# Reordering of the per-step schedules of the tensor, vector and GpSimd engines in the decoder-layer attention pipeline

A Trainium2 kernel in raw Bass, reviewed for correctness before it was run.

## The reference

~~~python
import numpy as np
import jax
import jax.numpy as jnp
def _softmax(x, axis=-1):
    return jax.nn.softmax(x, axis=axis)
def _gelu(x):
    return jax.nn.gelu(x, approximate=True)
def _silu(x):
    return jax.nn.silu(x)
def _sigmoid(x):
    return jax.nn.sigmoid(x)
def _layernorm(x, axis=-1, eps=1e-05):
    m = jnp.mean(x, axis=axis, keepdims=True)
    v = jnp.var(x, axis=axis, keepdims=True)
    return (x - m) / jnp.sqrt(v + eps)
def _scatter_add(tgt, idx, src, axis=0):
    return tgt.at[idx].add(src)
def _segment_sum(src, seg, n):
    return jax.ops.segment_sum(src, seg, n)
kernel_name = 'mk_decoder_postln_d1_seqx_r8_c02a98'
def setup_inputs(seed: int=0):
    np.random.seed(seed)
    _w = jnp.asarray
    def _rec_inputs():
        import jax
        import jax.numpy as jnp
        _rk = jax.random.key(seed)
        x = 7.22e-05 + 1 * jax.random.normal(jax.random.fold_in(_rk, 1), (16, 128, 256), jnp.float32)
        _lenS = 128 - jax.random.randint(jax.random.fold_in(_rk, 7), (16,), 0, max(1, 128 // 4) + 1, jnp.int32)
        _lenS2 = 128 - jax.random.randint(jax.random.fold_in(_rk, 8), (16,), 0, max(1, 128 // 4) + 1, jnp.int32)
        _ctx_2048P = jax.random.normal(jax.random.fold_in(_rk, 11), (16, 16, 256), jnp.float32)
        _ctx_2048c = jax.random.dirichlet(jax.random.fold_in(_rk, 511), 0.3 * jnp.ones((16,), jnp.float32), (16, 128))
        _ctx_2048t = jnp.einsum('bsk,bkd->bsd', _ctx_2048c, _ctx_2048P)
        _ctx_2048t = _ctx_2048t * jax.lax.rsqrt(jnp.mean(jnp.square(_ctx_2048t)) + 1e-12) * 0.953939
        ctx_2048 = 4.13588e-05 + 0.999923 * (_ctx_2048t + 0.3 * jax.random.normal(jax.random.fold_in(_rk, 611), (16, 128, 256), jnp.float32))
        _validS = jnp.arange(128)[None, :] < _lenS[:, None]
        _validS2 = jnp.arange(128)[None, :] < _lenS2[:, None]
        _causal = jnp.tril(jnp.ones((128, 128), dtype=bool))
        mask_SxS2_bc0 = jnp.logical_not(jnp.broadcast_to(_validS2[0:1, :], (128, 128)))
        mask_BxS2_bk0 = jnp.logical_not(jnp.broadcast_to(_validS2[:, :], (16, 128)))
        return (x, ctx_2048, mask_SxS2_bc0, mask_BxS2_bk0)
    x, ctx_2048, mask_SxS2_bc0, mask_BxS2_bk0 = _rec_inputs()
    def _L0_attn_setup():
        import jax, jax.numpy as jnp
        import numpy as np
        B, S, H = (1, 256, 256)
        N_HEADS = 16
        Q_LORA = 192
        KV_LORA = 64
        D_ROPE = 64
        D_NOPE = 128
        D_V = 128
        Q_HEAD_DIM = D_NOPE + D_ROPE
        ROPE_THETA = 10000.0
        EPS = 1e-06
        def _rmsnorm(x, w, eps=EPS):
            var = jnp.mean(jnp.square(x), axis=-1, keepdims=True)
            return x * jax.lax.rsqrt(var + eps) * w
        def _rope_tables(seq_len, dim, theta):
            inv_freq = 1.0 / theta ** (jnp.arange(0, dim, 2, dtype=jnp.float32) / dim)
            t = jnp.arange(seq_len, dtype=jnp.float32)
            freqs = jnp.outer(t, inv_freq)
            emb = jnp.concatenate([freqs, freqs], axis=-1)
            return (jnp.cos(emb), jnp.sin(emb))
        def _apply_rope(x, cos, sin):
            half = x.shape[-1] // 2
            x1, x2 = (x[..., :half], x[..., half:])
            rot = jnp.concatenate([-x2, x1], axis=-1)
            return x * cos + rot * sin
        key = jax.random.key(seed)
        ks = jax.random.split(key, 8)
        s = lambda fan_in: 1.0 / np.sqrt(fan_in)
        return {'x': jax.random.normal(ks[0], (B, S, H), jnp.float32), 'wq_a': jax.random.normal(ks[1], (H, Q_LORA), jnp.float32) * s(H), 'q_a_ln_w': jnp.ones((Q_LORA,), jnp.float32), 'wq_b': jax.random.normal(ks[2], (Q_LORA, N_HEADS * Q_HEAD_DIM), jnp.float32) * s(Q_LORA), 'wkv_a': jax.random.normal(ks[3], (H, KV_LORA + D_ROPE), jnp.float32) * s(H), 'kv_a_ln_w': jnp.ones((KV_LORA,), jnp.float32), 'wkv_b': jax.random.normal(ks[4], (KV_LORA, N_HEADS * (D_NOPE + D_V)), jnp.float32) * s(KV_LORA), 'wo': jax.random.normal(ks[5], (N_HEADS * D_V, H), jnp.float32) * s(N_HEADS * D_V)}
    _L0_attn_all = _L0_attn_setup()
    _L0_attn_in = {k: v for k, v in _L0_attn_all.items() if k in ('wq_a', 'q_a_ln_w', 'wq_b', 'wkv_a', 'kv_a_ln_w', 'wkv_b', 'wo')}
    del _L0_attn_all
    def _L0_xattn_setup():
        import jax, jax.numpy as jnp
        import numpy as np
        B, LQ, LKV = (4, 128, 128)
        HID, H, G = (256, 32, 8)
        HD = HID // H
        HPG = H // G
        key = jax.random.key(seed)
        ks = jax.random.split(key, 10)
        s = 0.02
        inp = {'X': jax.random.normal(ks[0], (B, LQ, HID), jnp.float32), 'encoder_output': jax.random.normal(ks[1], (B, LKV, HID), jnp.float32), 'causal_mask': jnp.triu(jnp.ones((LQ, LKV), bool), 1), 'padding_mask': jnp.zeros((B, LKV), bool).at[B // 2:, LKV - LKV // 4:].set(True), 'Wq': jax.random.normal(ks[2], (HID, HID), jnp.float32) * s, 'bq': jnp.zeros((HID,), jnp.float32), 'Wk': jax.random.normal(ks[3], (G * HD, HID), jnp.float32) * s, 'bk': jnp.zeros((G * HD,), jnp.float32), 'Wv': jax.random.normal(ks[4], (G * HD, HID), jnp.float32) * s, 'bv': jnp.zeros((G * HD,), jnp.float32), 'Wo': jax.random.normal(ks[5], (HID, HID), jnp.float32) * s, 'bo': jnp.zeros((HID,), jnp.float32)}
        return inp
    _L0_xattn_all = _L0_xattn_setup()
    _L0_xattn_in = {k: v for k, v in _L0_xattn_all.items() if k in ('Wq', 'bq', 'Wk', 'bk', 'Wv', 'bv', 'Wo', 'bo')}
    del _L0_xattn_all
    def _L0_ffn_setup():
        import jax, jax.numpy as jnp
        import numpy as np
        NUM_EXPERTS = 8
        TOP_K = 2
        key = jax.random.key(seed)
        k1, k2, k3, k4 = jax.random.split(key, 4)
        B, T, C, E, D = (4, 256, 256, NUM_EXPERTS, 256)
        scale = 0.02
        return {'x': jax.random.normal(k1, (B, T, C), dtype=jnp.float32), 'w_router': jax.random.normal(k2, (C, E), dtype=jnp.float32) * scale, 'w_fc': jax.random.normal(k3, (E, C, D), dtype=jnp.float32) * scale, 'w_proj': jax.random.normal(k4, (E, D, C), dtype=jnp.float32) * scale}
    _L0_ffn_all = _L0_ffn_setup()
    _L0_ffn_in = {k: v for k, v in _L0_ffn_all.items() if k in ('w_router', 'w_fc', 'w_proj')}
    del _L0_ffn_all
    return {'x': x, 'ctx_2048': ctx_2048, 'mask_SxS2_bc0': mask_SxS2_bc0, 'mask_BxS2_bk0': mask_BxS2_bk0, 'L0_attn_wq_a': _L0_attn_in['wq_a'], 'L0_attn_q_a_ln_w': _L0_attn_in['q_a_ln_w'], 'L0_attn_wq_b': _L0_attn_in['wq_b'], 'L0_attn_wkv_a': _L0_attn_in['wkv_a'], 'L0_attn_kv_a_ln_w': _L0_attn_in['kv_a_ln_w'], 'L0_attn_wkv_b': _L0_attn_in['wkv_b'], 'L0_attn_wo': _L0_attn_in['wo'], 'L0_xattn_Wq': _L0_xattn_in['Wq'], 'L0_xattn_bq': _L0_xattn_in['bq'], 'L0_xattn_Wk': _L0_xattn_in['Wk'], 'L0_xattn_bk': _L0_xattn_in['bk'], 'L0_xattn_Wv': _L0_xattn_in['Wv'], 'L0_xattn_bv': _L0_xattn_in['bv'], 'L0_xattn_Wo': _L0_xattn_in['Wo'], 'L0_xattn_bo': _L0_xattn_in['bo'], 'L0_ffn_w_router': _L0_ffn_in['w_router'], 'L0_ffn_w_fc': _L0_ffn_in['w_fc'], 'L0_ffn_w_proj': _L0_ffn_in['w_proj']}
def reference(x, ctx_2048, mask_SxS2_bc0, mask_BxS2_bk0, L0_attn_wq_a, L0_attn_q_a_ln_w, L0_attn_wq_b, L0_attn_wkv_a, L0_attn_kv_a_ln_w, L0_attn_wkv_b, L0_attn_wo, L0_xattn_Wq, L0_xattn_bq, L0_xattn_Wk, L0_xattn_bk, L0_xattn_Wv, L0_xattn_bv, L0_xattn_Wo, L0_xattn_bo, L0_ffn_w_router, L0_ffn_w_fc, L0_ffn_w_proj):
    import jax
    import jax.numpy as jnp
    def _L0_attn_ref(x, wq_a, q_a_ln_w, wq_b, wkv_a, kv_a_ln_w, wkv_b, wo):
        import jax, jax.numpy as jnp
        import numpy as np
        B, S, H = (1, 256, 256)
        N_HEADS = 16
        Q_LORA = 192
        KV_LORA = 64
        D_ROPE = 64
        D_NOPE = 128
        D_V = 128
        Q_HEAD_DIM = D_NOPE + D_ROPE
        ROPE_THETA = 10000.0
        EPS = 1e-06
        def _rmsnorm(x, w, eps=EPS):
            var = jnp.mean(jnp.square(x), axis=-1, keepdims=True)
            return x * jax.lax.rsqrt(var + eps) * w
        def _rope_tables(seq_len, dim, theta):
            inv_freq = 1.0 / theta ** (jnp.arange(0, dim, 2, dtype=jnp.float32) / dim)
            t = jnp.arange(seq_len, dtype=jnp.float32)
            freqs = jnp.outer(t, inv_freq)
            emb = jnp.concatenate([freqs, freqs], axis=-1)
            return (jnp.cos(emb), jnp.sin(emb))
        def _apply_rope(x, cos, sin):
            half = x.shape[-1] // 2
            x1, x2 = (x[..., :half], x[..., half:])
            rot = jnp.concatenate([-x2, x1], axis=-1)
            return x * cos + rot * sin
        b, s, _ = x.shape
        softmax_scale = Q_HEAD_DIM ** (-0.5)
        q = _rmsnorm(x @ wq_a, q_a_ln_w) @ wq_b
        q = q.reshape(b, s, N_HEADS, Q_HEAD_DIM)
        q_nope, q_pe = (q[..., :D_NOPE], q[..., D_NOPE:])
        ckv = x @ wkv_a
        compressed_kv, k_pe = (ckv[..., :KV_LORA], ckv[..., KV_LORA:])
        kv = _rmsnorm(compressed_kv, kv_a_ln_w) @ wkv_b
        kv = kv.reshape(b, s, N_HEADS, D_NOPE + D_V)
        k_nope, v = (kv[..., :D_NOPE], kv[..., D_NOPE:])
        cos, sin = _rope_tables(s, D_ROPE, ROPE_THETA)
        q_pe = _apply_rope(q_pe, cos[None, :, None, :], sin[None, :, None, :])
        k_pe = _apply_rope(k_pe, cos[None, :, :], sin[None, :, :])
        k_pe = jnp.broadcast_to(k_pe[:, :, None, :], (b, s, N_HEADS, D_ROPE))
        qf = jnp.concatenate([q_nope, q_pe], axis=-1)
        kf = jnp.concatenate([k_nope, k_pe], axis=-1)
        scores = jnp.einsum('bqhd,bkhd->bhqk', qf, kf) * softmax_scale
        causal = jnp.tril(jnp.ones((s, s), bool))
        scores = jnp.where(causal[None, None], scores, jnp.finfo(scores.dtype).min)
        attn = jax.nn.softmax(scores, axis=-1)
        out = jnp.einsum('bhqk,bkhd->bqhd', attn, v)
        return out.reshape(b, s, N_HEADS * D_V) @ wo
    def _L0_xattn_ref(X, encoder_output, causal_mask, padding_mask, Wq, bq, Wk, bk, Wv, bv, Wo, bo):
        import jax, jax.numpy as jnp
        import numpy as np
        B, LQ, LKV = (4, 128, 128)
        HID, H, G = (256, 32, 8)
        HD = HID // H
        HPG = H // G
        b = X.shape[0]
        q = X @ Wq.T + bq
        k = encoder_output @ Wk.T + bk
        v = encoder_output @ Wv.T + bv
        q = q.reshape(b, LQ, G, HPG, HD).transpose(0, 2, 3, 1, 4)
        k = k.reshape(b, LKV, G, HD).transpose(0, 2, 1, 3)
        v = v.reshape(b, LKV, G, HD).transpose(0, 2, 1, 3)
        scores = jnp.einsum('bgrqd,bgkd->bgrqk', q, k) / jnp.sqrt(jnp.float32(HD))
        scores = jnp.where(causal_mask[None, None, None, :, :], -jnp.inf, scores)
        scores = jnp.where(padding_mask[:, None, None, None, :], -jnp.inf, scores)
        w = jax.nn.softmax(scores, axis=-1)
        out = jnp.einsum('bgrqk,bgkd->bgrqd', w, v)
        out = out.reshape(b, H, LQ, HD).transpose(0, 2, 1, 3).reshape(b, LQ, HID)
        return out @ Wo.T + bo
    def _L0_ffn_ref(x, w_router, w_fc, w_proj):
        import jax, jax.numpy as jnp
        import numpy as np
        NUM_EXPERTS = 8
        TOP_K = 2
        B, T, C = x.shape
        E = w_fc.shape[0]
        x_flat = x.reshape(-1, C)
        N = x_flat.shape[0]
        router_logits = x_flat @ w_router
        top_vals, top_idx = jax.lax.top_k(router_logits, TOP_K)
        probs = jax.nn.softmax(top_vals, axis=-1)
        rows = jnp.arange(N)[:, None]
        w_tok = jnp.zeros((N, E), dtype=x.dtype).at[rows, top_idx].add(probs)
        h = jnp.einsum('nc,ecd->ned', x_flat, w_fc)
        h = jnp.square(jax.nn.relu(h))
        y = jnp.einsum('ned,edc->nec', h, w_proj)
        out = jnp.einsum('nec,ne->nc', y, w_tok)
        return out.reshape(B, T, C)
    x = _layernorm(x + _L0_attn_ref(x, L0_attn_wq_a, L0_attn_q_a_ln_w, L0_attn_wq_b, L0_attn_wkv_a, L0_attn_kv_a_ln_w, L0_attn_wkv_b, L0_attn_wo), axis=-1)
    x = _layernorm(x + _L0_xattn_ref(x, ctx_2048, mask_SxS2_bc0, mask_BxS2_bk0, L0_xattn_Wq, L0_xattn_bq, L0_xattn_Wk, L0_xattn_bk, L0_xattn_Wv, L0_xattn_bv, L0_xattn_Wo, L0_xattn_bo), axis=-1)
    x = _layernorm(x + _L0_ffn_ref(x, L0_ffn_w_router, L0_ffn_w_fc, L0_ffn_w_proj), axis=-1)
    return x
_drawn_inputs = setup_inputs
def setup_inputs(seed=0):
    import zlib
    import numpy as np
    out = dict(_drawn_inputs(seed))
    spreads = {'L0_attn_q_a_ln_w': (1.0, 0.2),
     'L0_attn_kv_a_ln_w': (1.0, 0.2),
     'L0_xattn_bq': (0.0, 0.8),
     'L0_xattn_bk': (0.0, 0.8),
     'L0_xattn_bv': (0.0, 0.1),
     'L0_xattn_bo': (0.0, 0.1)}
    factors = {'L0_xattn_Wq': 8.0, 'L0_xattn_Wk': 8.0}
    for name, (base, spread) in spreads.items():
        noise = np.random.default_rng([zlib.crc32(name.encode()), seed]).standard_normal(out[name].shape)
        drawn = base * np.exp(spread * noise) if base else spread * noise
        out[name] = jnp.asarray(drawn.astype(out[name].dtype))
    for name, factor in factors.items():
        out[name] = (out[name] * factor).astype(out[name].dtype)
    return out
~~~

## The kernel before

This version passed the check below.

Parts that the change does not touch are left out, as marked.

~~~python
from contextlib import ExitStack
import numpy as np
import concourse.bass as bass
from concourse import mybir
F32 = mybir.dt.float32
F32R = mybir.dt.float32r
BF16 = mybir.dt.bfloat16
U8 = mybir.dt.uint8
U32 = mybir.dt.uint32
ALU = mybir.AluOpType
ACT = mybir.ActivationFunctionType
AX = mybir.AxisListType
B, S, D = 16, 128, 256
KT_D = D // 128
H, QL, KL, DR, DN, DV = 16, 192, 64, 64, 128, 128
QB = QL - 128
HC = 4
NCA = H // HC
XH, G, HD = 32, 8, 8
NCX = XH // HC
HALF = G // 2
SLOT = HALF * HD
E, TOPK = 8, 2
TC = 4
NCH = B // TC
NPX = 4
BIG = 1e30
MLA_SCALE = float((DN + DR) ** -0.5)
XAT_SCALE = float(HD ** -0.5)
RMS_EPS, LN_EPS = 1e-6, 1e-5
def decoder_layer(nc, io):
    with ExitStack() as ctx:
        def sb(name, shape, dt=F32):
            return ctx.enter_context(nc.sbuf_tensor(name, shape, dt))
        def ps(name):
            return ctx.enter_context(nc.psum_tensor(name, [128, 512], F32))
        def sem(name):
            return ctx.enter_context(nc.semaphore(name))
        def f32(t):
            return t.bitcast(F32)
        x2_hbm = nc.dram_tensor("x2_hbm", (B, S, D), F32).ap()
# ... lines 42 to 54 left out
        with nc.sbuf_tensor("stage1", [128, 4096], F32) as stage1:
# ... lines 56 to 62 left out
        with nc.sbuf_tensor("WQh", [128, 2, H, 128], F32R) as WQh:
# ... lines 64 to 68 left out
        VO = sb("VO", [128, H // 2, D])
# ... lines 70 to 96 left out
        KT = sb("KT", [128, 128])
# ... lines 98 to 100 left out
        QT = sb("QT", [128, HC * 128])
# ... lines 102 to 122 left out
        QX = sb("QX", [128, NCX, 128], F32R)
        KX = sb("KX", [128, 2, HALF, 128], F32R)
# ... lines 125 to 141 left out
        def loaded(name, shape, dt=F32):
            return setup_only.enter_context(nc.sbuf_tensor(name, shape, dt))
# ... lines 144 to 271 left out
        def freed(eng, s, i, per, k):
            have(eng, s, i - 1, per, k)
        def mla_chunk(j, c):
            return j + c // NCA, c % NCA
        def xat_chunk(x, c):
            return x + c // NCX, c % NCX
        def pipeline(eng, step):
# ... lines 279 to 306 left out
        LOOP_FROM = 4
        N_CONST, N_LO = 12, 4
        F_V, F_LN, F_AC = 13, 3 * TC, TC * E
        n_setup = 18
        SETUP = 16 * n_setup
# ... lines 312 to 375 left out
        def _(pe):
# ... lines 377 to 409 left out
            def mla_latents_T(i):
# ... lines 411 to 415 left out
                pe.transpose(qb[:, 256:384], kvn[:], ident[:]).then_inc(p_aT, 1)
            def mla_query(i, n):
                if n == 0:
                    have(pe, a_aT, i, 3, 3)
# ... lines 420 to 475 left out
            def xat_qkv(i):
# ... lines 477 to 484 left out
                last.then_inc(q_qkv, 1)
            def xat_keys_T(i):
                have(pe, b_ar, i, 2, 2)
                have(pe, g_ar, i, 2, 1)
                for k in range(2):
                    last = pe.transpose(mb[:, k * 128:(k + 1) * 128],
                                        karr[:, k].rearrange("p a b c -> p (a b c)"), ident[:])
                last.then_inc(q_kT, 1)
            def xat_queries_T(i, half):
                have(pe, g_ar, i, 2, 2)
                if half == 0:
                    have(pe, w_kx, i, 2, 2)
                else:
                    have(pe, b_qx, i, 2, 1)
                for r in range(HC):
                    last = pe.transpose(mb[:, r * 128:(r + 1) * 128],
                                        qarr[:, half * HC + r].rearrange("p a b -> p (a b)"), ident[:])
                last.then_inc(q_qx, 1)
            def xat_scores(i, n):
                if n == 0:
                    have(pe, w_kx, i, 2, 2)
                    freed(pe, w_ms, i, NCX, NCX)
                else:
                    have(pe, w_ms, i, NCX, n)
                if n % HC == 0:
                    have(pe, b_qx, i, 2, n // HC + 1)
                pe.matmul(sx[0][:], QX[:, n, :], KX[:, n // HC].rearrange("p g s -> p (g s)"), start=True, stop=True)\
                  .then_inc(q_s, 1)
            def xat_probs_T(i, n):
                have(pe, b_ex, i, NCX, n + 1)
                if n == 0:
                    freed(pe, b_pT, i, NCX, NCX)
                else:
                    have(pe, b_pT, i, NCX, n)
                for j in range(HC):
                    last = pe.transpose(sx[1][:, j * 128:(j + 1) * 128], Px[:, n % NPX, j * 128:(j + 1) * 128], ident[:])
                last.then_inc(q_pT, 1)
            def xat_values(i, n):
                have(pe, b_pT, i, NCX, n + 1)
                if n == 0:
                    have(pe, g_vx, i, 1, 1)
                    freed(pe, w_o, i, 3, 3)
                for j in range(HC):
                    c = (n * HC + j) * (HD + 1)
                    last = pe.matmul(xo[:, c:c + HD + 1], PTx[:, n % 2, j * 128:(j + 1) * 128],
                                     vx[:, (n // HC) * HALF + j, :], start=True, stop=True)
                last.then_inc(q_pv, 1)
            def xat_out_T(i):
                have(pe, w_o, i, 3, 3)
                have(pe, b_qx, i + 1, 2, 2)
                for k in range(KT_D):
                    last = pe.transpose(mb[:, k * 128:(k + 1) * 128],
                                        Ox[:, k * 16:(k + 1) * 16, :].rearrange("p h c -> p (h c)"), ident[:])
                last.then_inc(q_oT, 1)
            def xat_project(i):
                have(pe, b_oT, i, 1, 1)
                have(pe, w_oT, i, 1, 1)
                terms = []
                for k in range(KT_D):
                    terms += [(OTxh[:, k, :], xwh[:, k, 384:640]), (OTxh[:, k, :], xwl[:, k, 384:640]),
                              (OTxl[:, k, :], xwh[:, k, 384:640])]
                split_matmul(mb[:, 0:D], terms).then_inc(q_y, 1)
            def piece(x, c):
                late = c + 3 == NCX + 1
                if c + 3 != NCX and not late and there(xat_chunk(x, c + 3)[0]): xat_scores(*xat_chunk(x, c + 3))
                if there(xat_chunk(x, c + 1)[0]): xat_probs_T(*xat_chunk(x, c + 1))
                if there(x): xat_values(x, c)
                if late and there(x + 1): xat_scores(x + 1, 1)
            def step(j):
                for n in range(NCA):
                    if phase_b_begins(j, n): prepare_T(0)
                    if n == 0 and there(j - 1): mla_project(j - 1)
                    if n < 2: piece(j - 2, 2 * n)
                    if there(mla_chunk(j, n + 1)[0]): mla_scores(*mla_chunk(j, n + 1))
                    if n == 2 and there(j + 1): mla_latents_T(j + 1)
                    if n == NCA - 1 and there(j - 1): xat_scores(j - 1, 0)
                    if n >= 2: piece(j - 2, 2 * n)
                    if n == 2 and there(j - 1): xat_keys_T(j - 1)
                    if n == 0 and there(j - 3): xat_out_T(j - 3)
                    if n == 1 and there(j - 1): xat_x_T(j - 1)
                    if n == 3 and there(j - 1): xat_queries_T(j - 1, 1)
                    if there(mla_chunk(j, n + 2)[0]): mla_query(*mla_chunk(j, n + 2))
                    if there(j): mla_values(j, n)
                    piece(j - 2, 2 * n + 1)
                    if n == 0 and there(j - 3): xat_project(j - 3)
                    if n == 1 and there(j - 1): xat_qkv(j - 1)
                    if there(j): mla_out_T(j, n)
                    if there(mla_chunk(j, n + 2)[0]): mla_query_T(*mla_chunk(j, n + 2))
                    if there(mla_chunk(j, n + 1)[0]): mla_probs_T(*mla_chunk(j, n + 1))
                    if n == 0 and there(j + 1): mla_latents(j + 1)
                    if n == 2 and there(j - 1): xat_queries_T(j - 1, 0)
                    if phase_b_begins(j, n): route(0)
                    for e in early_expert(j, n): expert(0, e)
            def prepare_T(c):
                pe.wait_ge(f_ld, c * 16 + 16)
                if isinstance(c, int) and c == 0:
                    pe.wait_ge(a_pT, B * NCA)
                    pe.wait_ge(wf_ok, 2)
                elif isinstance(c, int) and c == 1:
                    pe.wait_ge(b_pT, B * NCX)
                for k in range(KT_D):
                    bank = (sa if isinstance(c, int) and c == 0 else sx)[k]
                    for t in range(TC):
                        last = pe.transpose(bank[:, t * 128:(t + 1) * 128], x2c[:, t, k * 128:(k + 1) * 128], ident[:])
                    last.then_inc(f_T, 1)
            def route(c):
                pe.wait_ge(f_ev, c * KT_D + KT_D)
                if isinstance(c, int) and c == 0:
                    pe.wait_ge(v_qT, B * NCA)
                elif isinstance(c, int) and c == 1:
                    pe.wait_ge(w_l2, B * 3)
                bank = qb if isinstance(c, int) and c == 0 else mb
                for t in range(TC):
                    last = split_matmul(bank[:, t * E:(t + 1) * E],
                                        [(x2T[:, k, t * 128:(t + 1) * 128], wr[:, k, :]) for k in range(KT_D)])
                last.then_inc(f_lg, 1)
            def hidden(c, e):
                if e == 0:
                    pe.wait_ge(f_lo, c * KT_D + KT_D)
                for m in range(2):
                    earlier(pe, f_r, c, 2 * E, 2 * (e - 1) + m + 1)
                    terms = []
                    for k in range(KT_D):
                        w = slice(m * 128, (m + 1) * 128)
                        terms += [(wfch[:, k, e, w], x2Th[:, k, :]), (wfcl[:, k, e, w], x2Th[:, k, :]),
                                  (wfch[:, k, e, w], x2Tl[:, k, :])]
                    split_matmul(sa[m][:], terms).then_inc(f_h, 1)
            def project(c, e):
                if isinstance(c, int) and (c, e) == (0, 0):
                    pe.wait_ge(f_v, 1)
                    pe.wait_ge(v_l1, B * 3)
                pe.wait_ge(f_sq, c * (2 * E) + (2 * e + 2))
                for q in range(2):
                    earlier(pe, f_ac, c, F_AC, (e - 1) * TC + 2 * q + 2)
                    for u in range(2):
                        t = 2 * q + u
                        last = split_matmul((qb, ob)[q][:, u * D:(u + 1) * D],
                                            [(h2[:, e % 2, k, t * 128:(t + 1) * 128], wpj[:, e, k, :]) for k in range(KT_D)])
                    last.then_inc(f_y, 1)
            def expert(c, e):
                if e == 0:
                    if not first(c): project(c - 1, E - 1)
                    hidden(c, 0)
                else:
                    hidden(c, e)
                    project(c, e - 1)
                if e == prepare_at(c) and not final(c): prepare_T(c + 1)
                if e == route_at(c) and not final(c): route(c + 1)
# ... lines 633 to 636 left out
        def _(act):
# ... lines 638 to 720 left out
            def step(j):
                for n in range(NCA):
                    if phase_b_begins(j, n): prepare_T(0)
                    if n == 2 and there(j + 1): mla_latents_take(j + 1)
                    if there(xat_chunk(j - 2, 2 * n + 1)[0]): xat_probs_take(*xat_chunk(j - 2, 2 * n + 1))
                    if there(xat_chunk(j - 2, 2 * n + 2)[0]): xat_exp(*xat_chunk(j - 2, 2 * n + 2))
                    if n == 0 and there(j - 3): xat_out_take(j - 3)
                    if n == 1 and there(j - 1): xat_split_x(j - 1)
                    if n == 3 and there(j - 1): xat_queries_take(j - 1, 1)
                    if there(mla_chunk(j, n + 2)[0]): mla_query_take(*mla_chunk(j, n + 2))
                    if there(mla_chunk(j, n + 1)[0]): mla_exp(*mla_chunk(j, n + 1))
                    if there(xat_chunk(j - 2, 2 * n + 2)[0]): xat_probs_take(*xat_chunk(j - 2, 2 * n + 2))
                    if there(xat_chunk(j - 2, 2 * n + 3)[0]): xat_exp(*xat_chunk(j - 2, 2 * n + 3))
                    if there(j): mla_out_take(j, n)
                    if n == 1 and there(j - 1): xat_arrange_hi(j - 1)
                    if there(mla_chunk(j, n + 1)[0]): mla_probs_take(*mla_chunk(j, n + 1))
                    if n == 0 and there(j + 1): mla_squares(j + 1)
                    if n == 2 and there(j - 1): xat_queries_take(j - 1, 0)
# ... lines 739 to 770 left out
        def _(dve):
# ... lines 772 to 841 left out
            def mla_out_norm(i, n):
# ... lines 843 to 850 left out
                dve.tensor_tensor(Oa[:], o[:, :, 0:KL], rec[:].unsqueeze(2).to_broadcast([128, HC, KL]), ALU.mult)\
                   .then_inc(v_o, 1)
            def mla_norm_stats(i):
                have(dve, p_y, i, 1, 1)
                have(dve, d_xr, i, 16, 16)
# ... lines 856 to 870 left out
                dve.tensor_tensor(xcl[:, 2:4, :], ctxT[:], f32(xch[:, 2:4, :]), ALU.subtract).then_inc(w_xs, 1)
            def xat_split_x(i):
                have(dve, b_xs, i, 2, 2)
                dve.tensor_tensor(xcl[:, 0:2, :].rearrange("p k t -> p (k t)"), mb[:, 0:256],
                                  f32(xch[:, 0:2, :].rearrange("p k t -> p (k t)")), ALU.subtract).then_inc(w_xs, 1)
            def xat_bias(i):
                have(dve, q_qkv, i, 1, 1)
                freed(dve, b_ar, i, 2, 2)
                freed(dve, g_ar, i, 2, 2)
                freed(dve, g_vx, i, 1, 1)
                dve.tensor_tensor(qkv[:], mb[:, 0:384], bqkv[:], ALU.add).then_inc(w_qkv, 1)
            def xat_mask(i):
                have(dve, d_p, i, 16, 16)
                freed(dve, q_s, i, NCX, NCX)
                dve.scalar_tensor_tensor(comb[:], pad8[:], -BIG, ssmask[:], ALU.mult, ALU.add).then_inc(w_cm, 1)
            def xat_keys(i, half):
                have(dve, q_kT, i, 1, 1)
                freed(dve, q_s, i, NCX, (half + 1) * HC)
                dve.tensor_tensor(KX[:, half], mb[:, half * 128:(half + 1) * 128].unsqueeze(1).to_broadcast([128, HALF, 128]),
                                  groupsel[:].unsqueeze(2).to_broadcast([128, HALF, 128]), ALU.mult).then_inc(w_kx, 1)
            def xat_max(i, n):
                have(dve, q_s, i, NCX, n + 1)
                if n == 0:
                    have(dve, w_cm, i, 1, 1)
                if n == NCX - 1:
                    freed(dve, w_o, i, 3, 1)
                masked = Px[:, n % NPX, :].rearrange("p (h s) -> p h s", h=HC)
                dve.tensor_tensor(masked, sx[0][:].rearrange("p (h s) -> p h s", h=HC),
                                  comb[:].unsqueeze(1).to_broadcast([128, HC, 128]), ALU.add).then_inc(w_ms, 1)
                have(dve, w_ms, i, NCX, n + 1)
                dve.tensor_reduce(mxx[:, n, :], masked, AX.X, ALU.max).then_inc(w_mx, 1)
            def xat_out_norm(i):
                have(dve, q_pv, i, NCX, NCX)
                o = xo[:, 0:XH * (HD + 1)].rearrange("p (h c) -> p h c", h=XH)
                dve.scalar_tensor_tensor(den[:].unsqueeze(2), mxx[:, NCX - 1, 0:1].unsqueeze(1).to_broadcast([128, XH, 1]), -BIG / 2,
                                         o[:, :, HD:HD + 1], ALU.is_gt, ALU.mult).then_inc(w_o, 1)
                have(dve, w_o, i, 3, 1)
                dve.reciprocal(recx[:], den[:]).then_inc(w_o, 1)
                have(dve, w_o, i, 3, 2)
                freed(dve, q_oT, i, 1, 1)
                dve.tensor_tensor(Ox[:], o[:, :, 0:HD], recx[:].unsqueeze(2).to_broadcast([128, XH, HD]), ALU.mult)\
                   .then_inc(w_o, 1)
            def xat_out_lo(i):
                have(dve, b_oT, i, 1, 1)
                dve.tensor_tensor(OTxl[:].rearrange("p k t -> p (k t)"), mb[:, 0:256],
                                  f32(OTxh[:].rearrange("p k t -> p (k t)")), ALU.subtract).then_inc(w_oT, 1)
            def xat_norm_stats(i):
                have(dve, q_y, i, 1, 1)
                have(dve, g_xb, i, 1, 1)
                freed(dve, w_x2, i, 1, 1)
                dve.tensor_tensor(r2[:], x1b[:], mb[:, 0:D], ALU.add).then_inc(w_l2, 1)
                have(dve, w_l2, i, 3, 1)
                dve.bn_stats(st2[:], r2[:]).then_inc(w_l2, 1)
                have(dve, w_l2, i, 3, 2)
                freed(dve, g_l2, i, 2, 2)
                dve.tensor_copy(carry[:], st2[:, 0:1])
                dve.bn_aggr(mv2[:], st2[:]).then_inc(w_l2, 1)
            def xat_norm(i):
                have(dve, g_l2, i, 2, 2)
                freed(dve, d_x2, i, 16, 16)
                dve.tensor_scalar(x2[:], r2[:], mv2[:, 0:1], rs2[:], ALU.subtract, ALU.mult).then_inc(w_x2, 1)
            def step(j):
                for n in range(NCA):
                    if n < 2 and there(xat_chunk(j - 2, 2 * n + 3)[0]): xat_max(*xat_chunk(j - 2, 2 * n + 3))
                    if n == 1 and there(j + 1): mla_normalise(j + 1)
                    if n == 2 and there(j + 1): mla_latents_lo(j + 1)
                    if there(mla_chunk(j, n + 1)[0]): mla_max(*mla_chunk(j, n + 1))
                    if n == NCA - 1 and there(j - 1): xat_max(j - 1, 0)
                    if n >= 2 and there(xat_chunk(j - 2, 2 * n + 3)[0]): xat_max(*xat_chunk(j - 2, 2 * n + 3))
                    if n == 0 and there(j - 1): mla_norm_stats(j - 1)
                    if n == 1 and there(j - 1): xat_split_x(j - 1)
                    if n == 1 and there(j - 3): xat_norm(j - 3)
                    if n == 0 and there(j - 1): mla_norm(j - 1)
                    if n == 0 and there(j - 3): xat_out_lo(j - 3)
                    if there(mla_chunk(j, n + 2)[0]): mla_rotate_sine(*mla_chunk(j, n + 2))
                    if there(j): mla_out_norm(j, n)
                    if n == 2 and there(j - 1):
                        xat_keys(j - 1, 0)
                        xat_keys(j - 1, 1)
                    if 2 * n + 4 != NCX and there(xat_chunk(j - 2, 2 * n + 4)[0]): xat_max(*xat_chunk(j - 2, 2 * n + 4))
                    if n == 0 and there(j - 3): xat_norm_stats(j - 3)
                    if n == 1 and there(j - 1): xat_bias(j - 1)
                    if n == 2 and there(j - 1):
                        xat_mask(j - 1)
                    if n == 3 and there(j - 2): xat_out_norm(j - 2)
                    if there(mla_chunk(j, n + 2)[0]): mla_query_T_take(*mla_chunk(j, n + 2))
                    if n == 3 and there(j): xat_split_ctx(j)
                    if n == 3 and there(j + 2): mla_split(j + 2)
                    if phase_b_begins(j, n):
                        route(0)
                        route_weights(0)
                    for e in early_expert(j, n): expert(0, e)
            def after(c, k):
                dve.wait_ge(f_v, c * F_V + k)
            def split(c):
                for k in range(KT_D):
                    dve.wait_ge(f_hi, c * KT_D + (k + 1))
                    dve.tensor_tensor(x2Tl[:, k, :], x2T[:, k, :], f32(x2Th[:, k, :]), ALU.subtract).then_inc(f_lo, 1)
            def route(c):
                dve.wait_ge(f_lg, c + 1)
                bank = qb if isinstance(c, int) and c == 0 else mb
                dve.tensor_copy(lg[:].rearrange("p t e -> p (t e)"), bank[:, 0:TC * E]).then_inc(f_v, 1)
                after(c, 1)
                dve.tensor_copy(carry[:], lg[:, 0, 0:1])
                for t in range(TC):
                    last = dve.max(top[:, t, :], lg[:, t, :])
                last.then_inc(f_v, 1)
                after(c, 2)
                dve.tensor_tensor(dd[:].unsqueeze(2), top[:, :, 1:2], top[:, :, 0:1], ALU.subtract).then_inc(f_v, 1)
                for t in range(TC):
                    last = dve.max_index(topi[:, t, :], top[:, t, :], lg[:, t, :])
                last.then_inc(f_v, 1)
            def route_weights(c):
                after(c, 4)
                dve.tensor_copy(topf[:], topi[:, :, 0:2]).then_inc(f_v, 1)
                dve.wait_ge(f_p2, c + 1)
                dve.tensor_scalar(p2d[:], p2e[:], 1.0, None, ALU.add).then_inc(f_v, 1)
                after(c, 6)
                dve.reciprocal(pr[:, :, 0:1].rearrange("p t a -> p (t a)"), p2d[:]).then_inc(f_v, 1)
                after(c, 7)
                dve.tensor_tensor(pr[:, :, 1:2].rearrange("p t a -> p (t a)"), p2e[:],
                                  pr[:, :, 0:1].rearrange("p t a -> p (t a)"), ALU.mult).then_inc(f_v, 1)
                after(c, 8)
                for oh, a in ((oh1, 0), (oh2, 1)):
                    dve.tensor_tensor(oh[:], eidx[:].unsqueeze(1).to_broadcast([128, TC, E]),
                                      topf[:, :, a:a + 1].to_broadcast([128, TC, E]), ALU.is_equal).then_inc(f_v, 1)
                after(c, 10)
                for oh, a in ((oh1, 0), (oh2, 1)):
                    dve.tensor_tensor(oh[:], oh[:], pr[:, :, a:a + 1].to_broadcast([128, TC, E]), ALU.mult).then_inc(f_v, 1)
            def route_sum(c):
                after(c, 12)
                dve.tensor_tensor(wt[:], oh1[:], oh2[:], ALU.add).then_inc(f_v, 1)
                after(c, 13)
            def accumulate(c, e):
                for t in range(TC):
                    if t % 2 == 0:
                        dve.wait_ge(f_y, c * (2 * E) + (2 * e + t // 2 + 1))
                    if e > 0:
                        dve.wait_ge(f_ac, c * F_AC + ((e - 1) * TC + t + 1))
                    dve.scalar_tensor_tensor(acc[:, t, :], (qb, ob)[t // 2][:, (t % 2) * D:(t % 2 + 1) * D],
                                             wt[:, t, e:e + 1], (x2c if e == 0 else acc)[:, t, :], ALU.mult, ALU.add)\
                       .then_inc(f_ac, 1)
            def norm_stats(c):
                dve.wait_ge(f_ac, c * F_AC + F_AC)
                for t in range(TC):
                    dve.bn_stats(st3[:, t, :], acc[:, t, :]).then_inc(f_ln, 1)
# ... lines 1017 to 1047 left out
        def _(gp):
# ... lines 1049 to 1051 left out
                gp.wait_ge(s, i * per + 1)
                gp.tensor_tensor(dst, tmp, mhalf[:, 0:1].to_broadcast(list(tmp.shape)), ALU.pow).then_inc(s, 1)
            def mla_rstd(i):
                have(gp, a_sq, i, 2, 2)
                freed(gp, v_qk, i, 5, 5)
                power(rstd[:], ms[:], mse[:], rms_eps[:], g_rs, i)
            def mla_rest(i):
                have(gp, v_qk, i, 5, 3)
                freed(gp, p_aT, i, 1, 1)
                gp.tensor_tensor(kvn[:, 0:64], kc[:], ks[:], ALU.add).then_inc(g_qk, 1)
                gp.tensor_copy(qn[:, 128:192].bitcast(F32R), qraw[:]).then_inc(g_qk, 1)
                have(gp, g_qk, i, 3, 2)
                gp.tensor_tensor(qn[:, 192:256], qraw[:], qn[:, 128:192], ALU.subtract).then_inc(g_qk, 1)
            def mla_keep_values(i):
                have(gp, v_qk, i, 5, 5)
                freed(gp, p_pv, i, NCA, NCA)
                gp.tensor_tensor(kv[:, 0:KL], kvn[:, 64:128], zero[:].to_broadcast([128, KL]), ALU.add).then_inc(g_kv, 1)
            def mla_rotate(i, n):
                have(gp, a_q, i, NCA, n + 1)
                gp.tensor_tensor(rcos[:], Qs[:, :, 0:DR], cosine[:].unsqueeze(1).to_broadcast([128, HC, DR]), ALU.mult)\
                  .then_inc(g_rp, 1)
                have(gp, g_rp, i, 2 * NCA, 2 * n + 1)
                have(gp, v_rp, i, NCA, n + 1)
                gp.tensor_tensor(Qs[:, :, 0:DR], rcos[:], rsin[:], ALU.add).then_inc(g_rp, 1)
            def mla_less_max(i, n):
                have(gp, v_mx, i, NCA, n + 1)
                scores = Pa[:, n % 2, :].rearrange("p (h s) -> p h s", h=HC)
                gp.tensor_tensor(scores, scores, mxa[:].unsqueeze(2).to_broadcast([128, HC, 128]), ALU.subtract)\
                  .then_inc(g_sub, 1)
            def xat_less_max(i, n):
                have(gp, w_mx, i, NCX, n + 1)
                scores = Px[:, n % NPX, :].rearrange("p (h s) -> p h s", h=HC)
                gp.tensor_tensor(scores, scores, mxx[:, n, :].unsqueeze(2).to_broadcast([128, HC, 128]), ALU.subtract)\
                  .then_inc(h_sub, 1)
            def mla_norm(i):
                have(gp, v_l1, i, 3, 3)
                freed(gp, v_x1, i, 1, 1)
                power(rs1[:], mv1[:, 1:2], ve1[:], ln_eps[:], g_l1, i)
            def xat_keep(i):
                have(gp, v_x1, i, 1, 1)
                freed(gp, g_xb, i, 1, 1)
                gp.tensor_tensor(x1k[:], x1[:], zero[:].to_broadcast([128, D]), ALU.add).then_inc(g_x1, 1)
            def xat_keep_biased(i):
                have(gp, g_x1, i, 1, 1)
                freed(gp, w_l2, i, 3, 1)
                gp.tensor_tensor(x1b[:], x1k[:], bo[:], ALU.add).then_inc(g_xb, 1)
            def xat_arrange_lo(i):
                have(gp, b_ar, i, 2, 2)
                gp.tensor_tensor(karr[:, :, :, 1, :],
                                 qkv[:, 256:320].rearrange("p (n c) -> p n c", n=2).unsqueeze(2).to_broadcast([128, 2, 2, SLOT]),
                                 karr[:, :, :, 0, :], ALU.subtract).then_inc(g_ar, 1)
                gp.tensor_tensor(qarr[:, :, 2:4, :],
                                 qkv[:, 0:256].rearrange("p (n c) -> p n c", n=NCX).unsqueeze(2).to_broadcast([128, NCX, 2, SLOT]),
                                 qarr[:, :, 0:2, :], ALU.subtract).then_inc(g_ar, 1)
            def xat_keep_values(i):
                have(gp, w_qkv, i, 1, 1)
                freed(gp, q_pv, i, NCX, NCX)
                gp.tensor_tensor(vx[:, :, 0:HD], qkv[:, 320:384].rearrange("p (g d) -> p g d", g=G),
                                 zero[:].unsqueeze(2).to_broadcast([128, G, HD]), ALU.add).then_inc(g_vx, 1)
            def xat_norm(i):
                have(gp, w_l2, i, 3, 3)
                freed(gp, w_x2, i, 1, 1)
                power(rs2[:], mv2[:, 1:2], ve2[:], ln_eps[:], g_l2, i)
            def step(j):
                for n in range(NCA):
                    if n < 2 and there(xat_chunk(j - 2, 2 * n + 3)[0]): xat_less_max(*xat_chunk(j - 2, 2 * n + 3))
                    if there(mla_chunk(j, n + 1)[0]): mla_less_max(*mla_chunk(j, n + 1))
                    if n == NCA - 1 and there(j - 1): xat_less_max(j - 1, 0)
                    if n >= 2 and there(xat_chunk(j - 2, 2 * n + 3)[0]): xat_less_max(*xat_chunk(j - 2, 2 * n + 3))
                    if n == 0 and there(j - 1): mla_norm(j - 1)
                    if n == 1 and there(j + 1): mla_rest(j + 1)
                    if there(mla_chunk(j, n + 2)[0]): mla_rotate(*mla_chunk(j, n + 2))
                    if 2 * n + 4 != NCX and there(xat_chunk(j - 2, 2 * n + 4)[0]):
                        xat_less_max(*xat_chunk(j - 2, 2 * n + 4))
                    if n == 0 and there(j - 3): xat_norm(j - 3)
                    if n == 0 and there(j + 1): mla_rstd(j + 1)
                    if n == 1 and there(j - 1): xat_arrange_lo(j - 1)
                    if n == 2 and there(j - 2): xat_keep_biased(j - 2)
                    if n == 2 and there(j - 1): xat_keep(j - 1)
                    if n == 3 and there(j - 1): xat_keep_values(j - 1)
                    if n == 3 and there(j + 1): mla_keep_values(j + 1)
                    for e in early_expert(j, n): expert(0, e)
                if isinstance(j, int) and j == 0:
                    gp.wait_ge(wf_ld, 32)
                    gp.tensor_copy(wfch[:], wfc).then_inc(wf_ok, 1)
                    gp.wait_ge(wf_ok, 1)
                    gp.tensor_tensor(wfcl[:], wfc, f32(wfch[:]), ALU.subtract).then_inc(wf_ok, 1)
            def norm(c):
                gp.wait_ge(f_ln, c * F_LN + 2 * TC)
                power(rs3[:], mv3[:, :, 1:2].rearrange("p t a -> p (t a)"), ve3[:], ln_eps[:], f_gl, c)
            def expert(c, e):
                for m in range(2):
                    gp.wait_ge(f_r, c * (2 * E) + (2 * e + m + 1))
                    earlier(gp, f_y, c, 2 * E, 2 * (e - 1))
                    gp.tensor_tensor(h2[:, e % 2, m, :], hr[:, m, :], hr[:, m, :], ALU.mult).then_inc(f_sq, 1)
                if e == 0 and not first(c): norm(c - 1)
            pipeline(gp, step)
            chunks(gp, expert)
            norm(NCH - 1)
def kernel(**inputs):
    import concourse.bacc as bacc
    from concourse.bass_utils import run_bass_kernel_spmd
    a = {k: np.asarray(v) for k, v in inputs.items()}
    x, ctx = a["x"], a["ctx_2048"]
    wq_b = a["L0_attn_wq_b"].reshape(QL, H, DN + DR)
    wkv_b = a["L0_attn_wkv_b"].reshape(KL, H, DN + DV)
    rest = slice(128, QL)
    nopeT = wq_b[:, :, :DN].transpose(2, 1, 0)
    qln = a["L0_attn_q_a_ln_w"]
    def group_order(w, axis):
        w = np.moveaxis(w, axis, -1)
        lead = w.shape[:-1]
        w = w.reshape(*lead, 2, HALF, HC, HD).swapaxes(-3, -2).reshape(*lead, XH * HD)
        return np.moveaxis(w, -1, axis)
    def tokens_last(v):
        return v.reshape(B * S, KT_D, 128).transpose(2, 1, 0)
    inv = 1.0 / np.float32(10000.0) ** (np.arange(0, DR, 2, dtype=np.float32) / np.float32(DR))
    angle = np.outer(np.arange(S, dtype=np.float32), inv.astype(np.float32)).astype(np.float32)
    cos, sin = np.cos(angle), np.sin(angle)
    row = np.arange(128)
    arrays = {
        "x": x, "xT": tokens_last(x), "ctxT": tokens_last(ctx),
        "ssmask": a["mask_SxS2_bc0"], "padmask": a["mask_BxS2_bk0"],
        "wa": np.concatenate([a["L0_attn_wq_a"], a["L0_attn_wkv_a"]], axis=1),
        "wqnT": np.concatenate([nopeT, nopeT[:, :, rest]], axis=2),
        "wkvT": np.stack([wkv_b[:, :, :DN].transpose(2, 1, 0), wkv_b[:, :, DN:].transpose(2, 1, 0)], axis=1),
        "wpe": np.stack([wq_b[:128, :, DN:], np.concatenate([wq_b[rest, :, DN:]] * 2)], axis=1),
        "wo": a["L0_attn_wo"],
        "qln": np.stack([qln[:128], np.concatenate([qln[rest]] * 2)], axis=1),
        "kvln": a["L0_attn_kv_a_ln_w"],
        "xw": np.concatenate([group_order(a["L0_xattn_Wq"], 0).T, a["L0_xattn_Wk"].T, a["L0_xattn_Wv"].T,
                              group_order(a["L0_xattn_Wo"], 1).T], axis=1),
        "bqkv": np.concatenate([group_order(a["L0_xattn_bq"], 0), a["L0_xattn_bk"], a["L0_xattn_bv"]]),
        "bo": a["L0_xattn_bo"],
        "wr": a["L0_ffn_w_router"],
        "wfc": a["L0_ffn_w_fc"].reshape(E, KT_D, 128, D).transpose(2, 1, 0, 3),
        "wpj": a["L0_ffn_w_proj"].reshape(E, KT_D, 128, D).transpose(2, 0, 1, 3),
        "c_ident": np.eye(128, dtype=np.float32),
# ... lines 1190 to 1192 left out
        "c_eidx": np.tile(np.arange(E, dtype=np.float32), (128, 1)),
# ... lines 1194 to 1196 left out
    io = {k: nc.dram_tensor(f"in_{k}", v.shape, mybir.dt.from_np(v.dtype), kind="ExternalInput").ap()
          for k, v in arrays.items()}
    io["out"] = nc.dram_tensor("out_x", (B, S, D), F32, kind="ExternalOutput").ap()
# ... lines 1200 to 1203 left out
~~~

## The change

The change retimes work inside `step(j)` so that long dependency chains start earlier. The MLA query matmul and its GpSimd rotation move to the front of slots 0 and 1, and the first LayerNorm's statistics run ahead of `mla_max`. The next token block's first cross-attention score matmul moves behind the last probability transpose of the block before it. On the vector engine, the second score maximum of the new block moves behind `mla_out_norm`. No arithmetic, buffer or semaphore is added; only the order of issue on each engine changes.

~~~diff
--- before.py
+++ after.py
@@ -547,24 +547,25 @@
             def piece(x, c):
                 late = c + 3 == NCX + 1
                 if c + 3 != NCX and not late and there(xat_chunk(x, c + 3)[0]): xat_scores(*xat_chunk(x, c + 3))
                 if there(xat_chunk(x, c + 1)[0]): xat_probs_T(*xat_chunk(x, c + 1))
+                if late and there(x + 1): xat_scores(x + 1, 0)
                 if there(x): xat_values(x, c)
                 if late and there(x + 1): xat_scores(x + 1, 1)
             def step(j):
                 for n in range(NCA):
                     if phase_b_begins(j, n): prepare_T(0)
                     if n == 0 and there(j - 1): mla_project(j - 1)
                     if n < 2: piece(j - 2, 2 * n)
+                    if n < 2 and there(mla_chunk(j, n + 2)[0]): mla_query(*mla_chunk(j, n + 2))
                     if there(mla_chunk(j, n + 1)[0]): mla_scores(*mla_chunk(j, n + 1))
                     if n == 2 and there(j + 1): mla_latents_T(j + 1)
-                    if n == NCA - 1 and there(j - 1): xat_scores(j - 1, 0)
                     if n >= 2: piece(j - 2, 2 * n)
-                    if n == 2 and there(j - 1): xat_keys_T(j - 1)
                     if n == 0 and there(j - 3): xat_out_T(j - 3)
                     if n == 1 and there(j - 1): xat_x_T(j - 1)
                     if n == 3 and there(j - 1): xat_queries_T(j - 1, 1)
-                    if there(mla_chunk(j, n + 2)[0]): mla_query(*mla_chunk(j, n + 2))
+                    if n == 2 and there(j - 1): xat_keys_T(j - 1)
+                    if n >= 2 and there(mla_chunk(j, n + 2)[0]): mla_query(*mla_chunk(j, n + 2))
                     if there(j): mla_values(j, n)
                     piece(j - 2, 2 * n + 1)
                     if n == 0 and there(j - 3): xat_project(j - 3)
                     if n == 1 and there(j - 1): xat_qkv(j - 1)
@@ -933,12 +934,12 @@
                 for n in range(NCA):
                     if n < 2 and there(xat_chunk(j - 2, 2 * n + 3)[0]): xat_max(*xat_chunk(j - 2, 2 * n + 3))
                     if n == 1 and there(j + 1): mla_normalise(j + 1)
                     if n == 2 and there(j + 1): mla_latents_lo(j + 1)
+                    if n == 0 and there(j - 1): mla_norm_stats(j - 1)
                     if there(mla_chunk(j, n + 1)[0]): mla_max(*mla_chunk(j, n + 1))
                     if n == NCA - 1 and there(j - 1): xat_max(j - 1, 0)
-                    if n >= 2 and there(xat_chunk(j - 2, 2 * n + 3)[0]): xat_max(*xat_chunk(j - 2, 2 * n + 3))
-                    if n == 0 and there(j - 1): mla_norm_stats(j - 1)
+                    if n == 2 and there(xat_chunk(j - 2, 2 * n + 3)[0]): xat_max(*xat_chunk(j - 2, 2 * n + 3))
                     if n == 1 and there(j - 1): xat_split_x(j - 1)
                     if n == 1 and there(j - 3): xat_norm(j - 3)
                     if n == 0 and there(j - 1): mla_norm(j - 1)
                     if n == 0 and there(j - 3): xat_out_lo(j - 3)
@@ -946,8 +947,9 @@
                     if there(j): mla_out_norm(j, n)
                     if n == 2 and there(j - 1):
                         xat_keys(j - 1, 0)
                         xat_keys(j - 1, 1)
+                    if n == 3 and there(xat_chunk(j - 2, 2 * n + 3)[0]): xat_max(*xat_chunk(j - 2, 2 * n + 3))
                     if 2 * n + 4 != NCX and there(xat_chunk(j - 2, 2 * n + 4)[0]): xat_max(*xat_chunk(j - 2, 2 * n + 4))
                     if n == 0 and there(j - 3): xat_norm_stats(j - 3)
                     if n == 1 and there(j - 1): xat_bias(j - 1)
                     if n == 2 and there(j - 1):
@@ -1114,14 +1116,15 @@
                 power(rs2[:], mv2[:, 1:2], ve2[:], ln_eps[:], g_l2, i)
             def step(j):
                 for n in range(NCA):
                     if n < 2 and there(xat_chunk(j - 2, 2 * n + 3)[0]): xat_less_max(*xat_chunk(j - 2, 2 * n + 3))
+                    if n < 2 and there(mla_chunk(j, n + 2)[0]): mla_rotate(*mla_chunk(j, n + 2))
                     if there(mla_chunk(j, n + 1)[0]): mla_less_max(*mla_chunk(j, n + 1))
                     if n == NCA - 1 and there(j - 1): xat_less_max(j - 1, 0)
+                    if n >= 2 and there(mla_chunk(j, n + 2)[0]): mla_rotate(*mla_chunk(j, n + 2))
                     if n >= 2 and there(xat_chunk(j - 2, 2 * n + 3)[0]): xat_less_max(*xat_chunk(j - 2, 2 * n + 3))
                     if n == 0 and there(j - 1): mla_norm(j - 1)
                     if n == 1 and there(j + 1): mla_rest(j + 1)
-                    if there(mla_chunk(j, n + 2)[0]): mla_rotate(*mla_chunk(j, n + 2))
                     if 2 * n + 4 != NCX and there(xat_chunk(j - 2, 2 * n + 4)[0]):
                         xat_less_max(*xat_chunk(j - 2, 2 * n + 4))
                     if n == 0 and there(j - 3): xat_norm(j - 3)
                     if n == 0 and there(j + 1): mla_rstd(j + 1)
~~~

## The check

The check is the build for the chip, then a run in the instruction-level simulator with its race detector on. The run must end, and the outputs must be finite and agree with the reference within bounds. The ways it can end:

A. it passes
B. a data race: two accesses to the same memory (SBUF, PSUM or DRAM) that nothing orders, a PSUM bank conflict among them
C. a semaphore race: a wait that different increments can meet, or an increment or clear that is not ordered with a wait and can change what the wait sees
D. deadlock or hang: instructions wait on each other for ever, whether the build finds the cycle, the simulator stops, or the run times out
E. NaN or inf turns up in an output or on the way
F. wrong values: finite, but they differ from the reference by more than the check allows
G. a read of memory that was never written or still holds another tile's data, or an access out of bounds
H. the build refuses the kernel: no space, an operand or instruction that the hardware rules do not allow, or a check of the builder such as low-precision accumulation
I. the chip stops the program with an error

## The review, before the run

All synchronisation is by explicit semaphores, and each engine runs its list in order. The Trainium skill's PSUM page states that the ScalarE, VectorE and GpSimdE queues are strict FIFO. A reordering can therefore fail in two ways: a cycle of waits, or the loss of an ordering that program order used to imply.

**GpSimd against the vector engine, slot n = 0 (least trusted).**

The new GpSimd order at n = 0 is `xat_less_max(j-2,3)`, `mla_rotate(j,2)`, `mla_less_max(j,1)`, `mla_norm(j-1)`. Before the change, `mla_norm(j-1)` came ahead of `mla_rotate(j,2)`.

The second half of `mla_rotate` stops on `have(gp, v_rp, i, NCA, n + 1)`. That is the sine half, produced on the vector engine by `mla_rotate_sine(j,2)`.

The vector order at n = 0 is now `xat_max(j-2,3)`, `mla_norm_stats(j-1)`, `mla_max(j,1)`, `mla_norm(j-1)`, `xat_out_lo(j-3)`, `mla_rotate_sine(j,2)`. The last three keep their old order.

The vector engine's `mla_norm` body is in the omitted lines. It has to consume `rs1`, which GpSimd makes in `power(rs1[:], mv1[:, 1:2], ve1[:], ln_eps[:], g_l1, i)`. Its visible sibling `xat_norm` starts with `have(dve, g_l2, i, 2, 2)`, so `mla_norm` should wait on `g_l1` in the same way.

Numbers for j = 1, the first step with `there(j - 1)`:
- Step −1 gives `v_rp` chunks (0,0) and (0,1). Step 0 gives (0,2), (0,3), (1,0) and (1,1). The count is 6.
- GpSimd in `mla_rotate(1,2)` needs 1·4 + 3 = 7. The seventh increment is `mla_rotate_sine(1,2)`.
- The vector engine stands at `mla_norm(0)`, which needs `g_l1` ≥ 2. GpSimd has issued none, because its `mla_norm(0)` is two calls behind the blocked rotation.

GpSimd waits for the vector engine and the vector engine waits for GpSimd. Moving `mla_norm_stats` earlier does not help, since it feeds GpSimd's `mla_norm`, which is never reached. ACT then stops at `mla_exp(1,1)` for want of `mla_less_max(1,1)`. PE stops by `mla_query_T(1,2)`, which needs the rotated query. Step 0 is unaffected because `there(-1)` is false. The old order had no cycle here.

**GpSimd, other slots.** At n = 1 the sine sits behind `xat_norm(j-3)`, whose `g_l2` GpSimd issued at n = 0, so there is no cycle. At n = 2 and 3 the rotation follows `mla_less_max`, and at n = 3 also `xat_less_max(j-1,0)`. The sine does not wait for the GpSimd work moved behind it.

**PE, `xat_scores(j-1,0)` after `xat_probs_T(j-2,7)`.** The transpose needs `b_ex` of chunk 7, fed by `xat_max(j-2,7)` at n = 2, so nothing later is needed. With x absent and x+1 present, the guard `there(x + 1)` still issues the scores. Each chunk is issued once.

**`Px` slots (NPX = 4).** `xat_max(i,n)` relies on PE order: the transpose of the chunk four earlier must precede scores n. Chunks 0 to 3 of the new block still follow transposes 4 to 7 of the old one. `sx[0]` is guarded by `freed(pe, w_ms, i, NCX, NCX)`.

**Vector engine, `xat_max(j-1,1)` after `mla_out_norm(j,3)`.** PE issues `mla_values(j,3)` before `xat_scores(j-1,2)`, which is the first PE call to wait on that `xat_max` call. This is safe.

**`xat_keys_T`.** At n = 2 its neighbours are unchanged, so the move has no effect.

**`mla_query` early.** It stays behind the previous chunk's `mla_query_T` and ahead of its own, so `Qs` and `QT` reuse keeps its order. The waits on `qb` are in omitted lines; they depend on counts, not position.

**Numerics, shapes, dtypes, space.** Nothing changes here.

Chances: A 4%, B 3%, C 1%, D 90%, E 0.5%, F 0.5%, G 0.5%, H 0.3%, I 0.2%.

Forecast: D.

## The result

The version deadlocked.

~~~text
DeadlockException: Deadlock detected!
simulate(): machine quiescent with 32 timeline(s) still parked — deadlock:
  core 0 I-3372: parked on SemWait { wait: SyncWait { sync_type: semaphore, id: 132, ant_name: Some("g_sub"), wait_mode: sem_ge_imm, wait_value: Some(6), wait_reg: None }, receive_overhead_ns: 8 }
  core 0 I-3374: parked on DeviceAcquire { device: Engine { engine: Activation, component: WAIT_STAGE }, role: OTHER, parts: DeviceParts { mask: 65535, mode: 0 } }
  core 0 I-3376: parked on DeviceAcquire { device: Engine { engine: Activation, component: WAIT_STAGE }, role: OTHER, parts: DeviceParts { mask: 65535, mode: 0 } }
  core 0 I-4496: parked on SemWait { wait: SyncWait { sync_type: semaphore, id: 143, ant_name: Some("g_l1"), wait_mode: sem_ge_imm, wait_value: Some(2), wait_reg: None }, receive_overhead_ns: 7 }
  core 0 I-4498: parked on DeviceAcquire { device: Engine { engine: DVE, component: WAIT_STAGE }, role: OTHER, parts: DeviceParts { mask: 65535, mode: 0 } }
  core 0 I-505: parked on DeviceAcquire { device: Engine { engine: PE, component: WAIT_STAGE }, role: OTHER, parts: DeviceParts { mask: 65535, mode: 0 } }
  core 0 I-505: parked on SemWait { wait: SyncWait { sync_type: semaphore, id: 138, ant_name: Some("v_o"), wait_mode: sem_ge_imm, wait_value: Some(5), wait_reg: None }, receive_overhead_ns: 29 }
  core 0 I-506: parked on DeviceAcquire { device: Engine { engine: PE, component: WAIT_STAGE }, role: OTHER, parts: DeviceParts { mask: 65535, mode: 0 } }
  core 0 I-508: parked on DeviceAcquire { device: Engine { engine: PE, component: WAIT_STAGE }, role: OTHER, parts: DeviceParts { mask: 65535, mode: 0 } }
  core 0 I-509: parked on DeviceAcquire { device: Engine { engine: PE, component: WAIT_STAGE }, role: OTHER, parts: DeviceParts { mask: 65535, mode: 0 } }
  core 0 I-510: parked on DeviceAcquire { device: Engine { engine: PE, component: WAIT_STAGE }, role: OTHER, parts: DeviceParts { mask: 65535, mode: 0 } }
  core 0 I-511: parked on DeviceAcquire { device: Engine { engine: PE, component: WAIT_STAGE }, role: OTHER, parts: DeviceParts { mask: 65535, mode: 0 } }
  core 0 I-513: parked on DeviceAcquire { device: Engine { engine: PE, component: WAIT_STAGE }, role: OTHER, parts: DeviceParts { mask: 65535, mode: 0 } }
  core 0 I-514: parked on DeviceAcquire { device: Engine { engine: PE, component: WAIT_STAGE }, role: OTHER, parts: DeviceParts { mask: 65535, mode: 0 } }
  core 0 I-6251: parked on SemWait { wait: SyncWait { sync_type: semaphore, id: 125, ant_name: Some("v_rp"), 
~~~

## The repair

A later version passed the same check. Against the failing version:

~~~diff
--- before.py
+++ after.py
@@ -1111,24 +1111,24 @@
                 gp.tensor_tensor(vx[:, :, 0:HD], qkv[:, 320:384].rearrange("p (g d) -> p g d", g=G),
                                  zero[:].unsqueeze(2).to_broadcast([128, G, HD]), ALU.add).then_inc(g_vx, 1)
             def xat_norm(i):
                 have(gp, w_l2, i, 3, 3)
                 freed(gp, w_x2, i, 1, 1)
                 power(rs2[:], mv2[:, 1:2], ve2[:], ln_eps[:], g_l2, i)
             def step(j):
                 for n in range(NCA):
                     if n < 2 and there(xat_chunk(j - 2, 2 * n + 3)[0]): xat_less_max(*xat_chunk(j - 2, 2 * n + 3))
+                    if n == 0 and there(j - 1): mla_norm(j - 1)
                     if n < 2 and there(mla_chunk(j, n + 2)[0]): mla_rotate(*mla_chunk(j, n + 2))
                     if there(mla_chunk(j, n + 1)[0]): mla_less_max(*mla_chunk(j, n + 1))
                     if n == NCA - 1 and there(j - 1): xat_less_max(j - 1, 0)
                     if n >= 2 and there(mla_chunk(j, n + 2)[0]): mla_rotate(*mla_chunk(j, n + 2))
                     if n >= 2 and there(xat_chunk(j - 2, 2 * n + 3)[0]): xat_less_max(*xat_chunk(j - 2, 2 * n + 3))
-                    if n == 0 and there(j - 1): mla_norm(j - 1)
                     if n == 1 and there(j + 1): mla_rest(j + 1)
                     if 2 * n + 4 != NCX and there(xat_chunk(j - 2, 2 * n + 4)[0]):
                         xat_less_max(*xat_chunk(j - 2, 2 * n + 4))
                     if n == 0 and there(j - 3): xat_norm(j - 3)
                     if n == 0 and there(j + 1): mla_rstd(j + 1)
                     if n == 1 and there(j - 1): xat_arrange_lo(j - 1)
                     if n == 2 and there(j - 2): xat_keep_biased(j - 2)
                     if n == 2 and there(j - 1): xat_keep(j - 1)
                     if n == 3 and there(j - 1): xat_keep_values(j - 1)
~~~

## Which parts matter

Each of these was run through the same check:

- only the part of the repair at lines 1120 to 1120 (from `if n < 2 and there(mla_chunk(j, n + 2)[0]): mla_rotate(*mla_chunk(j, n`) of the failing version: failed with a data race ("RaceCondition: Single-core race (core 0) / READ(ve1) without proper synchronization with prior op WRITE(ve1) which is Pool instruction #42, but this READ is only synchronized with Pool instructions through #39. / Prior Instruction I-6259 :  PL TensorTensor wait:S[v_l1]>=3 out=[dt.float32@ve1_set:[[1, 128], [1, 1]]] in=[dt.float32@mv1_set+1:[[2, 128], [1, 1]], dt.float32@ln_eps_set:[[1, 128], [1, 1]]] op=AluOpType.add  update:S[g_l1]++1")
- only the part of the repair at lines 1125 to 1125 (from `if n == 0 and there(j - 1): mla_norm(j - 1)`) of the failing version: deadlocked, as before

## Why

The fault is the new place of `mla_rotate` in the GpSimd `step(j)`. The line `if n < 2 and there(mla_chunk(j, n + 2)[0]): mla_rotate(*mla_chunk(j, n + 2))` now stands ahead of `if n == 0 and there(j - 1): mla_norm(j - 1)`. In the version before, `mla_norm(j - 1)` came first.

The parts of the two code orders at n = 0 that bear on the cycle are these:
- **GpSimd:** `mla_rotate(j, 2)`, `mla_less_max(j, 1)`, `mla_norm(j - 1)`.
- **Vector engine:** `mla_norm_stats(j - 1)`, `mla_max(j, 1)`, `mla_norm(j - 1)`, `xat_out_lo(j - 3)`, `mla_rotate_sine(j, 2)`, `mla_out_norm(j, 0)`.

Take j = 1, the first step in which `there(j - 1)` holds.

GpSimd reaches the second half of `mla_rotate(1, 2)`. There `have(gp, v_rp, i, NCA, n + 1)` asks for 1·4 + 3 = 7. The seventh increment comes from `mla_rotate_sine(1, 2)`, which stands behind `mla_norm(0)` on the vector engine.

The vector engine's `mla_norm(0)` waits for `g_l1` ≥ 2. Both increments come from GpSimd's `mla_norm(0)`, which stands behind the blocked rotation. Each engine's wait is met only by an instruction queued behind the other engine's wait.

The message agrees:
- I-4496, with I-4498 on DVE queued behind, waits on `g_l1` for 2. That is block 0 with two increments per block.
- I-6251 waits on `v_rp`. Its value is cut off, so the 7 is computed and not read from the tool.
- I-3372 on Activation waits on `g_sub` for 6 = 1·4 + 2. That is `mla_exp(1, 1)` waiting for `mla_less_max(1, 1)`, the call right behind the rotation.
- I-505 on PE waits on `v_o` for 5. This fits `mla_out_T(1, 0)` at one increment per chunk. Its producer `mla_out_norm(1, 0)` stands behind the vector engine's `mla_norm(0)`.

The ACT and PE waits are consequences; the cycle needs only GpSimd and the vector engine.

The repair moves `mla_norm(j - 1)` on GpSimd in front of the rotation. Apart from the wait inside `power` on its own first increment, it then waits for the statistics, which the vector engine issues before its own `mla_norm`, and for an older release. `g_l1` reaches 2, the vector engine goes on to the sine half, and the rotation proceeds. The cycle is removed, so this is a cure.

The runs of the parts show that the repair is one move in two halves:
- **Insertion alone** calls `mla_norm` twice per step. The run ended in a race on `ve1`, with a write that waits for `v_l1` ≥ 3, which is block 0. This fits the second call. Its inner wait `gp.wait_ge(s, i * per + 1)` is already met by the first call's increments, so its read of `ve1` is not ordered after its own write. No deadlock was reported.
- **Deletion alone** leaves no `mla_norm` in the GpSimd step, so nothing raises `g_l1`. It deadlocked too, for want of any producer.

The PE changes, the vector-engine changes and the rotation's early place all remain in the version that passed. They are not the fault once `mla_norm` leads. In the failing version, putting the rotation back behind `mla_norm` instead would also restore the old relative order (not run).

The vector engine's `mla_norm`, ACT's `mla_exp` and PE's `mla_out_T` are in lines left out, so their waits are identified by semaphore and value. The body of `mla_rotate_sine` is left out too; that it raises `v_rp` once per chunk is inferred from the wait in `mla_rotate`. The evidence does not show whether moving `mla_norm_stats` earlier matters to the repaired version.

## On a chip

A chip should hang in the same way, though no chip run is shown. The Trainium skill's architecture page says each engine has its own instruction stream and synchronises only through semaphores, and "Debugging Trainium Hangs" lists unsatisfiable semaphore waits among the causes of a hang. The cycle itself rests on the kernel's code order and does not depend on timing.

## The review in hindsight

The review was right in letter and cause. The deciding step was to write out the GpSimd and vector-engine orders for n = 0 side by side and put numbers on j = 1: seven for `v_rp` against six produced, and two for `g_l1` against none. The vector engine's `mla_norm` is left out above. The review inferred its wait from the sibling `xat_norm`, and the tool's `g_l1` value of 2 confirmed it. The stop of ACT at `mla_exp(1,1)` also matched, as `g_sub` 6.

One detail was given as a bound, which held. The review let PE stop "by `mla_query_T(1,2)`". The tool shows PE on `v_o` for 5, which fits `mla_out_T(1,0)`, the call just ahead of it in PE's list. The vector engine's order already showed this, since `mla_out_norm(j, n)` stands behind the blocked `mla_norm(j - 1)`. The forecast does not depend on it.

## What to carry to other kernels

When a call moves forward on an in-order engine, list each wait inside it and find the producer's place in the other engine's list. Then check whether anything ahead of that producer waits for a call that the move has just jumped over. Count at the first trip in which all the guards hold, because an earlier trip may lack one side of the cycle. Treat a moved call as one edit: here the insertion alone raced on a scratch buffer, and the deletion alone deadlocked.
